# A change to a kernel

A Trainium2 kernel in raw Bass. Each change is traced through the code before it is run; then its result is given, and at the end why.

## The inputs

From the reference program:

~~~python
kernel_name = 'mk_prb_d1_jaxref_r8_0a79ff'
_drawn_inputs = setup_inputs
def setup_inputs(seed: int=0):
    np.random.seed(seed)
    _w = jnp.asarray
    def _L0_attn_setup():
        import jax, jax.numpy as jnp
        import numpy as np
        D_MODEL = 128
        N_HEADS = 16
        D_HEAD = 64
        LAMBDA_INIT = 0.8
        key = jax.random.key(seed)
        ks = jax.random.split(key, 6)
        B, S = (2, 256)
        std = 0.02
        x = jax.random.normal(ks[0], (B, S, D_MODEL), dtype=jnp.float32)
        Wq = jax.random.normal(ks[1], (D_MODEL, 2 * N_HEADS * D_HEAD), dtype=jnp.float32) * std
        Wk = jax.random.normal(ks[2], (D_MODEL, 2 * N_HEADS * D_HEAD), dtype=jnp.float32) * std
        Wv = jax.random.normal(ks[3], (D_MODEL, 2 * N_HEADS * D_HEAD), dtype=jnp.float32) * std
        Wo = jax.random.normal(ks[4], (N_HEADS * D_HEAD, D_MODEL), dtype=jnp.float32) * std
        lq1 = jnp.zeros((D_HEAD,), dtype=jnp.float32)
        lk1 = jnp.zeros((D_HEAD,), dtype=jnp.float32)
        lq2 = jnp.zeros((D_HEAD,), dtype=jnp.float32)
        lk2 = jnp.zeros((D_HEAD,), dtype=jnp.float32)
        return {'x': x, 'Wq': Wq, 'Wk': Wk, 'Wv': Wv, 'Wo': Wo, 'lq1': lq1, 'lk1': lk1, 'lq2': lq2, 'lk2': lk2}
    _L0_attn_in = _L0_attn_setup()
    def _L0_ffn_setup():
        import jax, jax.numpy as jnp
        import numpy as np
        T, Z, D_DIM = (8, 256, 128)
        N_EXP, P_SLOT, H = (64, 32, 128)
        LN_EPS = 1e-05
        key = jax.random.key(seed)
        k = jax.random.split(key, 5)
        s = 0.02
        return {'x': jax.random.normal(k[0], (T, Z, D_DIM), dtype=jnp.float32), 'phi_w': jax.random.normal(k[1], (N_EXP * P_SLOT, D_DIM), dtype=jnp.float32) * s, 'phi_b': jax.random.normal(k[2], (N_EXP * P_SLOT,), dtype=jnp.float32) * s, 'expert_w': jax.random.normal(k[3], (N_EXP, D_DIM, H), dtype=jnp.float32) * s, 'expert_b': jax.random.normal(k[4], (N_EXP, H), dtype=jnp.float32) * s}
    _L0_ffn_in = _L0_ffn_setup()
    _d = {'L0_attn_x': _L0_attn_in['x'], 'L0_attn_Wq': _L0_attn_in['Wq'], 'L0_attn_Wk': _L0_attn_in['Wk'], 'L0_attn_Wv': _L0_attn_in['Wv'], 'L0_attn_Wo': _L0_attn_in['Wo'], 'L0_attn_lq1': _L0_attn_in['lq1'], 'L0_attn_lk1': _L0_attn_in['lk1'], 'L0_attn_lq2': _L0_attn_in['lq2'], 'L0_attn_lk2': _L0_attn_in['lk2'], 'L0_ffn_phi_w': _L0_ffn_in['phi_w'], 'L0_ffn_phi_b': _L0_ffn_in['phi_b'], 'L0_ffn_expert_w': _L0_ffn_in['expert_w'], 'L0_ffn_expert_b': _L0_ffn_in['expert_b']}
    _x0 = _d['L0_attn_x']
    _d['L0_attn_x'] = jax.random.normal(jax.random.fold_in(jax.random.key(seed), 1), (16, 256, 128), dtype=_x0.dtype)
    del _x0
    return _d
def setup_inputs(seed=0):
    import zlib
    import numpy as np
    out = dict(_drawn_inputs(seed))
    spreads = {'L0_attn_lq1': (0.0, 2.0),
     'L0_attn_lk1': (0.0, 2.0),
     'L0_attn_lq2': (0.0, 0.8),
     'L0_attn_lk2': (0.0, 0.8)}
    factors = {'L0_attn_Wq': 8.0,
     'L0_attn_Wk': 8.0,
     'L0_attn_Wv': 8.0,
     'L0_attn_Wo': 8.0,
     'L0_ffn_phi_b': 64.0,
     'L0_ffn_phi_w': 8.0,
     'L0_ffn_expert_w': 8.0,
     'L0_ffn_expert_b': 55.394}
    for name, (base, spread) in spreads.items():
        noise = np.random.default_rng([zlib.crc32(name.encode()), seed]).standard_normal(out[name].shape)
        drawn = base * np.exp(spread * noise) if base else spread * noise
        out[name] = jnp.asarray(drawn.astype(out[name].dtype))
    for name, factor in factors.items():
        out[name] = (out[name] * factor).astype(out[name].dtype)
    return out
~~~

## The kernel

This version passes the check below. Parts that the changes do not touch are left out, as marked.

~~~python
from contextlib import ExitStack
import numpy as np
import concourse.bass as bass
from concourse import mybir
from concourse.alu_op_type import AluOpType as ALU
F32 = mybir.dt.float32
F32R = mybir.dt.float32r
BF16 = mybir.dt.bfloat16
ACT = mybir.ActivationFunctionType
AX = mybir.AxisListType
P = 128
NB, S, D = 16, 256, 128
NT = NB * S
NTT = NT // P
DH = 64
NH = 16
NHH = 2 * NH
G = 4
NG = NHH // G
GV = G * DH
NPAIR = NB // 2
PT = 2 * S
NU = NG * NPAIR
NV = 2 * NU
NE, NP_, NS_ = 64, 32, 2048
NST = NS_ // P
BK = 512
EB = BK // NP_
# ... lines 29 to 34 left out
ITER = NTT
EW = NE // 8
def wait(eng, sem, value):
    if value > 0:
        eng.wait_ge(sem, value)
# ... lines 40 to 49 left out
def load_projections(eng, env, g):
    raw = env["a_raw"][:].rearrange("p (n s r d) -> p n s r d", n=2, s=2, r=2)
    for n, name in enumerate(("wq", "wk")):
# ... lines 53 to 60 left out
def value_halves(env):
    for n, scale in enumerate((OUT_SCALE, env["neg_lam"][:])):
        cols = slice(n * P, (n + 1) * P)
        yield scale, env["v_raw"][:, cols], [w[:, cols] for w in env["v_w"]]
def projections_high(nc, act, env, g):
    act.wait_ge(env["a_raw_in"], 32 * (g + 1))
    nc.scalar.activation(env["a_w"][0][:], env["a_raw"][:], ACT.Copy).then_inc(env["a_hi"], 1)
# ... lines 68 to 75 left out
def values_low(nc, dve, env, g):
    for n, (scale, src, dst) in enumerate(value_halves(env)):
# ... lines 78 to 80 left out
def output_high(nc, act, env, g):
    act.wait_ge(env["wo_raw_in"], 32 * (g + 1))
    nc.scalar.activation(env["wo_w"][0][:], env["wo_raw"][:], ACT.Copy).then_inc(env["wo_hi"], 1)
# ... lines 84 to 87 left out
def setup_phase(nc, env):
    NBANK = 6
    with ExitStack() as ctx:
        def sb(name, shape, dt=F32):
            return ctx.enter_context(nc.sbuf_tensor(name, shape, dt))
        def sem(name):
            return ctx.enter_context(nc.semaphore(name))
        phi_w = sb("phi_w", [P, NST, D])
# ... lines 96 to 100 left out
        stats = sb("stats", [P, NTT, 6])
        mv = sb("mv", [P, NTT, 2])
        var = sb("var", [P, NTT])
        root = sb("root", [P, NTT])
        rstd = sb("rstd", [P, NTT])
        quot = sb("quot", [P, NTT])
        shift = sb("shift", [P, NTT])
        ps = ctx.enter_context(nc.psum_tensor("ps_setup", [P, NBANK, BK], F32))
        x_loaded = [sem(f"x_loaded{c}") for c in range(4)]
        loaded = {n: sem("loaded_" + n) for n in ("phi", "l")}
        s_const = sem("s_const")
        job_done = sem("job_done")
        hi_out = sem("hi_out")
        lo_out = sem("lo_out")
        ln_step = sem("ln_step")
        var_root = sem("var_root")
        xn_dve, xn_act = sem("xn_dve"), sem("xn_act")
        lam_step = sem("lam_step")
        lam_exp = sem("lam_exp")
# ... lines 120 to 122 left out
        QT = NTT // 4
        N_DVE = 5
        jobs = [("phi", i) for i in range(4)] + [("x", i) for i in range(8)]
        def parts(kind, i):
            return [t[:, i * BK:(i + 1) * BK] for t in (phiT if kind == "phi" else xT)]
        block = ctx.enter_context(nc.Block())
        @block.sync
        def _(sp):
# ... lines 131 to 133 left out
            for i, v in enumerate(("lq1", "lk1", "lq2", "lk2")):
# ... lines 135 to 148 left out
        def _(pool):
# ... lines 150 to 157 left out
            nc.gpsimd.memset(env["xt_acc"][:], 0.0)
        @block.scalar
        def _(act):
# ... lines 161 to 165 left out
            def take_hi(n):
                act.wait_ge(job_done, n + 1)
                nc.scalar.activation(parts(*jobs[n])[0], ps[:, n % NBANK, :], ACT.Copy).then_inc(hi_out, 1)
            act.wait_ge(ln_step, 1)
            nc.scalar.activation(root[:], var[:], ACT.Sqrt).then_inc(var_root, 1)
# ... lines 171 to 176 left out
            for t in range(4 * N_DVE, NTT):
                ins = nc.scalar.activation(x_sb[:, t, :], x_sb[:, t, :], ACT.Identity, bias=shift[:, t:t + 1],
                                           scale=rstd[:, t:t + 1])
                if t % 4 == 3:
                    ins.then_inc(xn_act, 1)
# ... lines 182 to 187 left out
        def _(dve):
            for half in range(2):
                tiles = range(half * NTT // 2, (half + 1) * NTT // 2)
                for t in tiles:
                    if t % QT == 0:
                        dve.wait_ge(x_loaded[t // QT], 16)
                    nc.vector.bn_stats(stats[:, t, :], x_sb[:, t, :])
                dve.drain()
                for t in tiles:
                    nc.vector.bn_aggr(mv[:, t, :], stats[:, t, :])
            dve.drain()
            nc.vector.tensor_scalar(var[:], mv[:, :, 1], EPS, None, ALU.add).then_inc(ln_step, 1)
# ... lines 200 to 206 left out
            nc.vector.tensor_tensor(quot[:], quot[:], var[:], ALU.mult).then_inc(ln_step, 1)
# ... lines 208 to 216 left out
            for t in range(4 * N_DVE):
                ins = nc.vector.tensor_scalar(x_sb[:, t, :], x_sb[:, t, :], mv[:, t, 0:1], rstd[:, t:t + 1],
                                              ALU.subtract, ALU.mult)
                if t % 4 == 3:
                    ins.then_inc(xn_dve, 1)
# ... lines 222 to 237 left out
        def _(pe):
            pe.wait_ge(s_const, 4)
            for n, (kind, i) in enumerate(jobs):
# ... lines 241 to 254 left out
def main_phase(nc, env):
    with ExitStack() as ctx:
        def sb(name, shape, dt=F32):
            return ctx.enter_context(nc.sbuf_tensor(name, shape, dt))
        def psum(name, banks):
            return ctx.enter_context(nc.psum_tensor(name, [P, banks, BK], F32))
        def sem(name):
            return ctx.enter_context(nc.semaphore(name))
        o_t = [sb(f"o_t{h}", [P, PT], F32R) for h in range(2)]
        qk = [sb(f"qk{q}", [P, 4, PT]) for q in range(2)]
        v_sb = [sb(f"v_sb{q}", [P, 4, GV]) for q in range(2)]
        e0 = [sb(f"e0{q}", [P, G, P]) for q in range(2)]
        e1 = [sb(f"e1{q}", [P, G, S]) for q in range(2)]
        pT = sb("pT", [P, 3, BK])
        neg_max = sb("neg_max", [P, 2, 2 * G])
        total = sb("total", [P, 2, 2 * G])
        inv = sb("inv", [P, 2, 2 * G])
        fxn = sb("fxn", [P, D])
        logit, disp = env["logit"], env["disp"]
        gmax = sb("gmax", [P, 4, EB])
        dsum = sb("dsum", [P, 4, EB])
        dinv = sb("dinv", [P, 4, EB])
        m_run = sb("m_run", [P, BK])
        c_run = sb("c_run", [P, BK])
        ps_tu, ps_s, ps_t, ps_o = psum("ps_tu", 2), psum("ps_s", 3), psum("ps_t", 2), psum("ps_o", 1)
        free_banks = [ps_s[:, 0, :], ps_s[:, 1, :], ps_s[:, 2, :], ps_t[:, 0, :]]
        xs_in, fx_in, bias_in = env["xs_in"], env["fx_in"], env["bias_in"]
        fxn_in = sem("fxn_in")
        qk_mm, v_mm, lg_mm, xt_mm, t_mm, av_mm, wo_mm = (
            sem(n) for n in ("qk_mm", "v_mm", "lg_mm", "xt_mm", "t_mm", "av_mm", "wo_mm"))
        s_mm = [sem(f"s_mm{k}") for k in range(3)]
        odd_half = sem("odd_half")
        qk_dve, qk_act, v_out, lg_out, xt_out, t_out, o_hi, o_lo, wo_out = (
            sem(n) for n in ("qk_dve", "qk_act", "v_out", "lg_out", "xt_out", "t_out", "o_hi", "o_lo", "wo_out"))
        max_done, exp_done, inv_done, norm_done = (sem(n) for n in ("max_done", "exp_done", "inv_done", "norm_done"))
        g_done, d_sub, d_exp, d_sum, d_inv, d_norm = (
# ... lines 291 to 304 stand in the diff
        P_BANK = (0, 1, "t0", "t1")
        V_BANK = (0, 1)
        T_BANK = ("t0", "t1", "s2")
        WO_BANK, LG_BANK = "t0", 0
        c_stored = [[sem(f"c_stored{r}{j}") for j in range(4)] for r in range(2)]
        SB = (1, 2, 0)
        def xt_bank(t, j):
            return j % 2 if t == LAST else 1
        def slot_of(i):
            return 2 * (i % 2) + i // 2
        def bank_of(buf, t, j):
            return buf[:, (t % 2) * NS_ + j * BK:(t % 2) * NS_ + (j + 1) * BK]
        def by_expert(ap):
# ... lines 318 to 321 left out
        xT, phiT, o_acc, xt_acc = env["xT"], env["phiT"], env["o_acc"], env["xt_acc"]
# ... lines 323 to 327 left out
        def run(step):
            for it in range(ITER + 2):
# ... lines 330 to 332 left out
        def _(sp):
            def load_xs(unit, q, pair):
                if not live(unit, NU):
# ... lines 336 to 339 left out
            def load_tile(it):
                if live(it, NTT):
                    wait(sp, xt_mm, 4 * it)
                    wait(sp, lg_mm, 4 * (it + 1))
                if live(it + 1, NTT):
                    for h in range(2):
                        sp.dma_start(f32(fx[h][:]), f32(xT[h][:, (it + 1) * P:(it + 2) * P])).then_inc(fx_in, 16)
                if live(it, NTT):
                    sp.dma_start(fxn[:], x_sb[:, it, :]
                                 ).then_inc(fxn_in, 16)
            def store_weights(t, j):
                if live(t, NTT):
                    sp.wait_ge(c_exp, 4 * t + j + 1)
                    sp.dma_start(c_dram[t, j], bank_of(logit, t, j)).then_inc(c_stored[t % 2][j], 16)
            def iteration(it, kk, g):
                load_xs(2 * it + 2, 0, (2 * kk + 2) % NPAIR)
                store_weights(*back(it, 0, 6))
                store_weights(*back(it, 1, 6))
                if live(g + 1, NG):
# ... lines 359 to 367 left out
                store_weights(*back(it, 2, 6))
                store_weights(*back(it, 3, 6))
                load_tile(it)
            for it in range(ITER - 1):
                iteration(it, it % PER, it // PER)
            for q in range(2):
                sp.wait_ge(xs_in[q], 16 * NU)
            sp.wait_ge(fx_in, 32 * NTT)
            def load_experts(c):
                sp.dma_start(expert_weights(env, EW * c, EW), env["expert_w"][EW * c:EW * (c + 1)].rearrange(
                    "n d h -> d n h")).then_inc(env["ew_in"], 16)
            for c in range(7):
                load_experts(c)
            for n in range(2):
                load_weights(sp, env, n)
            iteration(ITER - 1, (ITER - 1) % PER, (ITER - 1) // PER)
            sp.wait_ge(fxn_in, 16 * NTT)
            load_experts(7)
            sp.wait_ge(xt_mm, 4 * LAST)
            per_tile = env["expert_b"].rearrange("(t r) h -> r t h", r=4)
# ... lines 388 to 395 stand in the diff
        @block.tensor
        def _(pe):
            last_use = {}
            def take_bank(b, by, count):
                if b in last_use:
                    wait(pe, *last_use[b])
                last_use[b] = (by, count)
                return BANKS[b]
            def transposes(v, q, k):
                if k == 0:
                    pe.wait_ge(norm_done, v + 1)
                bank = take_bank(T_BANK[k], t_out, 3 * v + k + 1)
                for i in range(4):
# ... lines 409 to 416 left out
            def scores(v, j, unit):
# ... lines 418 to 421 left out
                def head(i, tile):
                    rows, c0 = slice((i % 2) * DH, (i % 2 + 1) * DH), b * S
                    queries = qk[q][rows, i // 2, c0 + tile * P:c0 + (tile + 1) * P]
                    keys = qk[q][rows, 2 + i // 2, c0:c0 + (tile + 1) * P]
                    if tile == 0:
                        out = ps_s[:, 0, i * P:(i + 1) * P]
                    else:
                        out = ps_s[:, 1 + i % 2, (i // 2) * S:(i // 2 + 1) * S]
# ... lines 430 to 445 left out
            def logits(t, j):
                pe.wait_ge(fx_in, 32 * (t + 1))
                out = take_bank(LG_BANK, lg_out, 4 * t + j + 1)
                product3(pe, out, fx[0][:], fx[1][:], phiT[0][:, j * BK:(j + 1) * BK],
                         phiT[1][:, j * BK:(j + 1) * BK]).then_inc(lg_mm, 1)
            def dispatch(t, j):
# ... lines 452 to 454 left out
                out = take_bank(xt_bank(t, j), xt_out, 4 * t + j + 1)
                pe.matmul(out, fxn[:], bank_of(disp, t, j), start=True, stop=True).then_inc(xt_mm, 1)
            def output(v, j, unit):
# ... lines 458 to 462 left out
                for part in range(3):
                    for i in range(G) if part == 2 else (2 * part, 2 * part + 1):
                        rows, cols = slice((i % 2) * DH, (i % 2 + 1) * DH), slice(i * DH, (i + 1) * DH)
                        if part < 2:
                            mm = pe.matmul(ps_o[rows, 0, b * S:(b + 1) * S], v_sb[q][:, 2 * b, cols],
                                           pT[:, part, (i % 2) * S:(i % 2 + 1) * S],
                                           start=(b == 0 and part == 0), stop=False, skip_group_check=True)
# ... lines 470 to 482 left out
            def make_v(unit, q, g, half, b):
# ... lines 484 to 487 left out
                for i in range(2):
                    w = slice((2 * half + i) * P, (2 * half + i + 1) * P)
                    mm = product3(pe, out[:, i * GV:(i + 1) * GV], xs[q][0][:, w], xs[q][1][:, w], v_w[0][:], v_w[1][:])
                mm.then_inc(v_mm, 1)
            def times_wo(unit, g, b):
                pe.wait_ge(env["wo_hi"], g + 1)
                pe.wait_ge(env["wo_lo"], g + 1)
                pe.wait_ge(o_hi, unit + 1)
                pe.wait_ge(o_lo, unit + 1)
                out = take_bank(b, wo_out, unit + 1)
                product3(pe, out, wo_w[0][:], wo_w[1][:], o_t[0][:], o_t[1][:]).then_inc(wo_mm, 1)
            def step(it, j, g, kk):
                v = 4 * it + j
                unit = 2 * it + j // 2
                if live(v - 2, NV):
                    for k in range(3):
                        transposes(v - 2, j % 2, k)
                if j % 2 == 1:
                    if live(unit + 1, NU):
                        for i in range(G):
                            project(unit + 1, (j // 2 + 1) % 2, g + 1 if (kk, j) == (PER - 1, 3) else g, i, P_BANK[i])
                else:
                    if live(unit, NU):
                        for half in range(2):
                            make_v(unit, (j // 2) % 2, g, half, V_BANK[half])
                    if live(unit - 2, NU) and v != NV + 2:
                        times_wo(unit - 2, g - 1 if kk == 0 else g, WO_BANK)
                if live(v, NV):
                    scores(v, j, unit)
                if v == NV + 1:
                    dispatch(LAST, 1)
                if live(v - 2, NV):
                    output(v - 2, (j + 2) % 4, unit - 1)
                if live(it, NTT):
# ... lines 522 to 546 stand in the diff
                        mm = pe.matmul(free_banks[c][NP_ * r:NP_ * (r + 1), (t % 4) * P:(t % 4 + 1) * P],
                                       xhT[:, t * P + NP_ * r:t * P + NP_ * (r + 1)],
                                       expert_weights(env, e, 1)[:, 0, :], start=True, stop=True,
                                       skip_group_check=True)
                mm.then_inc(y_mm, 1)
        @block.scalar
        def _(act):
            def transposed_out(v, q, k):
                if live(v, NV):
                    act.wait_ge(t_mm, 3 * v + k + 1)
                    wait(act, av_mm, v)
                    nc.scalar.activation(pT[:, k, :], BANKS[T_BANK[k]], ACT.Copy).then_inc(t_out, 1)
            def softmax_exp(v, j):
# ... lines 560 to 563 left out
                for n, k in enumerate(SB):
                    for i in range(G if k == 0 else 2):
# ... lines 566 to 570 left out
                        ins = nc.scalar.activation(dst, dst, ACT.Exp,
                                                   bias=neg_max[:, q, c:c + 1], scale=-1.0, accum_out=total[:, q, c:c + 1])
                    ins.then_inc(exp_done, 1)
            def take_v(unit, j, half):
                if live(unit, NU):
                    act.wait_ge(v_mm, 2 * unit + half + 1)
                    wait(act, av_mm, 2 * (unit - 1))
                    nc.scalar.activation(v_sb[(j // 2) % 2][:, 2 * half:2 * half + 2, :],
                                         BANKS[V_BANK[half]].rearrange("p (t n) -> p t n", t=2),
                                         ACT.Copy).then_inc(v_out, 1)
            def take_keys(unit, q, i, b):
                act.wait_ge(qk_mm, G * unit + i + 1)
                nc.scalar.activation(qk[q][:, i, :], BANKS[b], ACT.Copy).then_inc(qk_act, 1)
            def step(it, j, g, kk):
                v = 4 * it + j
                unit = 2 * it + j // 2
                if j % 2 == 0:
                    if live(unit - 2, NU):
                        act.wait_ge(av_mm, 2 * (unit - 1))
                        wait(act, wo_mm, unit - 2)
                        nc.scalar.activation(o_t[0][:], ps_o[:, 0, :], ACT.Copy).then_inc(o_hi, 1)
# ... lines 592 to 596 left out
                elif live(unit + 1, NU):
# ... lines 598 to 600 left out
                if live(t, NTT):
                    act.wait_ge(c_sub, 4 * t + jj + 1)
                    bank = bank_of(logit, t, jj)
                    nc.scalar.activation(bank, bank, ACT.Exp).then_inc(c_exp, 1)
                t, jj = back(it, j, 1)
                if live(t, NTT):
                    act.wait_ge(d_sub, 4 * t + jj + 1)
                    bank = bank_of(disp, t, jj)
                    nc.scalar.activation(bank, bank, ACT.Exp).then_inc(d_exp, 1)
                if live(v, NV):
                    softmax_exp(v, j)
                if live(g + 1, NG) and (kk, j) == (PER - 1, 1):
                    act.wait_ge(qk_mm, G * NPAIR * (g + 1))
                    projections_high(nc, act, env, g + 1)
                if live(g + 1, NG) and (kk, j) == (PER - 1, 2):
                    act.wait_ge(v_mm, 2 * NPAIR * (g + 1))
                    values_high(nc, act, env, g + 1)
                if live(g, NG) and (kk, j) == (0, 2) and g > 0:
                    act.wait_ge(wo_mm, NPAIR * g)
                    output_high(nc, act, env, g)
# ... lines 621 to 633 stand in the diff
                    nc.scalar.activation(part, part, ACT.Tanh).then_inc(th, 1)
                else:
                    for t in range(4 * c, 4 * c + 4):
# ... lines 637 to 647 stand in the diff
        def _(dve):
            def bank_max(v, j):
                q = j % 2
                for n, k in enumerate(SB):
                    dve.wait_ge(s_mm[k], v + 1)
                    if n == 0:
                        wait(dve, exp_done, 3 * (v - 1))
                    heads, width, here = (G, P, mask[:, P:S]) if k == 0 else (2, S, mask[:])
                    c = 0 if k == 0 else G + 2 * (k - 1)
                    for i in range(heads):
                        part = ps_s[:, k, i * width:(i + 1) * width]
                        dst = e0[q][:, i, :] if k == 0 else e1[q][:, 2 * (k - 1) + i, :]
                        nc.vector.tensor_tensor_reduce(out=dst, in0=part, in1=here, scale=-1.0, scalar=HIGHEST,
# ... lines 661 to 666 left out
            def next_queries(it, j, i):
                unit = 2 * it + j // 2 + 1
                if live(unit, NU):
                    take_queries(unit, (j // 2 + 1) % 2, i, P_BANK[i])
            def take_slots(t, j):
                if live(t, NTT):
                    dve.wait_ge(xt_mm, 4 * t + j + 1)
                    wait(dve, xt_out, 4 * (t - 1) + j + 1)
                    acc = xt_acc[:, j * BK:(j + 1) * BK]
                    nc.vector.tensor_tensor(acc, BANKS[xt_bank(t, j)], acc, ALU.add).then_inc(xt_out, 1)
            def inverse(v, q):
                if live(v, NV):
# ... lines 679 to 681 left out
            def take_logits(t, j):
# ... lines 683 to 685 left out
                if t >= 2:
                    dve.wait_ge(c_bank, 3 * (t - 2) + max(j, 1))
                    dve.wait_ge(c_stored[t % 2][j], 16 * (t // 2))
                nc.vector.tensor_tensor(bank_of(logit, t, j), BANKS[LG_BANK],
                                        bias[:, j * BK:(j + 1) * BK], ALU.add).then_inc(lg_out, 1)
            def group_max(t, j):
# ... lines 692 to 694 left out
                nc.vector.tensor_reduce(gmax[:, j, :], by_expert(bank_of(logit, t, j)), AX.X,
                                        ALU.max).then_inc(g_done, 1)
            def slot_max(t, j):
                if live(t, NTT) and j > 0:
                    wait(dve, m_bank, 3 * t + j - 1)
                    wait(dve, m_done, t)
                    before = bank_of(logit, t, 0) if j == 1 else m_run[:]
                    nc.vector.tensor_tensor(m_run[:], before, bank_of(logit, t, j), ALU.max).then_inc(m_bank, 1)
            def slot_max_end(t):
                if live(t, NTT):
# ... lines 705 to 709 left out
            def dispatch_sum(t, j):
                if live(t, NTT):
                    dve.wait_ge(d_exp, 4 * t + j + 1)
                    nc.vector.tensor_reduce(dsum[:, j, :], by_expert(bank_of(disp, t, j)), AX.X,
                                            ALU.add).then_inc(d_sum, 1)
            def dispatch_inverse(t, j):
                if live(t, NTT):
# ... lines 717 to 720 left out
            def slot_sum(t):
                if live(t, NTT):
                    dve.wait_ge(c_bank, 3 * (t + 1))
                    wait(dve, c_sum, t)
                    nc.vector.tensor_reduce(c_all[:, t * NP_:(t + 1) * NP_],
                                            by_expert(c_run[:]).rearrange("p e s -> p s e"), AX.X,
                                            ALU.add).then_inc(c_sum, 1)
            def slot_inverse(t):
                if live(t, NTT):
                    dve.wait_ge(c_sum, t + 1)
                    part = c_all[:, t * NP_:(t + 1) * NP_]
                    nc.vector.reciprocal(part, part).then_inc(c_inv, 1)
            def take_wo(unit, b):
                dve.wait_ge(wo_mm, unit + 1)
                wait(dve, wo_out, unit)
                o = o_acc[:, (unit % NPAIR) * PT:(unit % NPAIR + 1) * PT]
                nc.vector.tensor_tensor(o, BANKS[b], o, ALU.add).then_inc(wo_out, 1)
            def step(it, j, g, kk):
# ... lines 739 to 741 left out
                if j % 2 == 1:
# ... lines 743 to 747 left out
                    if live(g + 1, NG) and (kk, j) == (PER - 1, 3):
                        values_low(nc, dve, env, g + 1)
                    if live(g, NG) and (kk, j) == (0, 3) and g > 0:
                        output_low(nc, dve, env, g)
                else:
                    if live(unit - 2, NU):
                        dve.wait_ge(o_hi, unit - 1)
                        nc.vector.tensor_tensor(o_t[1][:], ps_o[:, 0, :], f32(o_t[0][:]), ALU.subtract
                                                ).then_inc(o_lo, 1)
                    dispatch_sum(*back(it, j, 2))
                    dispatch_inverse(*back(it, j, 2))
                    slot_max(*back(it, j, 1))
                    if live(unit - 2, NU) and v != NV + 2:
                        take_wo(unit - 2, WO_BANK)
                if live(v, NV):
                    bank_max(v, j)
                if live(g + 1, NG) and (kk, j) == (PER - 1, 2):
                    projections_low(nc, dve, env, g + 1)
# ... lines 766 to 774 stand in the diff
                take_slots(it - 1, j)
                if live(it, NTT):
                    group_max(it, j)
# ... lines 778 to 792 stand in the diff
            dve.drain()
            nc.vector.tensor_scalar(var[:], mv[:, :, 1], EPS, None, ALU.add).then_inc(ln2, 1)
            dve.wait_ge(root_done, 1)
            nc.vector.reciprocal(quot[:], root[:]).then_inc(ln2, 1)
            dve.wait_ge(ln2, 2)
            nc.vector.tensor_tensor(quot[:], quot[:], var[:], ALU.mult).then_inc(ln2, 1)
            dve.wait_ge(ln2, 3)
            nc.vector.tensor_tensor(quot[:], quot[:], root[:], ALU.add).then_inc(ln2, 1)
            dve.wait_ge(ln2, 4)
            nc.vector.tensor_scalar(quot[:], quot[:], 0.5, None, ALU.mult).then_inc(ln2, 1)
            dve.wait_ge(ln2, 5)
            nc.vector.reciprocal(rstd[:], quot[:]).then_inc(ln2, 1)
            dve.wait_ge(ln2, 6)
            nc.vector.scalar_tensor_tensor(out=shift[:], in0=mv[:, :, 0], scalar=-1.0, in1=rstd[:], op0=ALU.mult,
                                           op1=ALU.mult).then_inc(ln2, 1)
            for t in range(NDVE):
                ins = nc.vector.tensor_scalar(xslot[:, t, :], xslot[:, t, :], mv[:, t, 0:1], rstd[:, t:t + 1],
# ... lines 810 to 832 stand in the diff
        def _(pool):
            def step(it, j, g, kk):
                v = 4 * it + j
                t, jj = back(it, j, 1)
                if live(t, NTT):
                    pool.wait_ge(g_done, 4 * t + jj + 1)
                    wait(pool, xt_mm, 4 * (t - 2) + jj + 1)
                    nc.gpsimd.tensor_tensor(by_expert(bank_of(disp, t, jj)), by_expert(bank_of(logit, t, jj)),
                                            gmax[:, jj, :].unsqueeze(2).to_broadcast([P, EB, NP_]),
                                            ALU.subtract).then_inc(d_sub, 1)
                if live(v - 1, NV):
                    q = (j + 1) % 2
                    pool.wait_ge(inv_done, v)
# ... lines 846 to 849 left out
                def add_banks():
                    t, jj = back(it, j, 7)
                    if live(t, LAST) and jj > 0:
                        pool.wait_ge(c_exp, 4 * t + jj + 1)
                        wait(pool, c_bank, 3 * t + jj - 1)
                        wait(pool, c_sum, t)
                        so_far = bank_of(logit, t, 0) if jj == 1 else c_run[:]
                        nc.gpsimd.tensor_tensor(c_run[:], so_far, bank_of(logit, t, jj), ALU.add).then_inc(c_bank, 1)
                if it < ITER:
                    add_banks()
                t, jj = back(it, j, 2)
                if live(t, NTT):
                    pool.wait_ge(d_inv, 4 * t + jj + 1)
                    bank = by_expert(bank_of(disp, t, jj))
                    nc.gpsimd.tensor_tensor(bank, bank, dinv[:, jj, :].unsqueeze(2).to_broadcast([P, EB, NP_]),
                                            ALU.mult).then_inc(d_norm, 1)
                if it >= ITER:
                    add_banks()
                t, jj = back(it, j, 5)
                if live(t, NTT):
                    pool.wait_ge(m_done, t + 1)
                    bank = by_expert(bank_of(logit, t, jj))
# ... lines 872 to 882 stand in the diff
    return place[:, at:at + count * D].rearrange("p (n d) -> p n d", d=D)
def normalise(eng, env, c, i):
    part = env["c_back"][c % len(env["c_back"])][:, i, :].rearrange("p (e s) -> p e s", s=NP_)
    t = 4 * (c // 4) + i
    return eng.tensor_tensor(part, part, env["c_all"][:, t * NP_:(t + 1) * NP_].unsqueeze(1)
                             .to_broadcast([P, EB, NP_]), ALU.mult)
def load_weights(eng, env, n):
    p, j = divmod(n, 4)
    q = n % len(env["c_back"])
    eng.dma_start(env["c_back"][q], env["c_dram"][4 * p:4 * p + 4, j].rearrange("t p n -> p t n")
                  ).then_inc(env["c_back_in"][q], 16)
def combine_phase(nc, env):
    with ExitStack() as ctx:
        def sb(name, shape, dt=F32):
            return ctx.enter_context(nc.sbuf_tensor(name, shape, dt))
        def psum(name, banks):
            return ctx.enter_context(nc.psum_tensor(name, [P, banks, BK], F32))
        def sem(name):
            return ctx.enter_context(nc.semaphore(name))
# ... lines 902 to 904 left out
        NC = NST * NPAIR
        c_hi, c_lo = (sb(n, [P, R, BK], F32R) for n in ("c_hi", "c_lo"))
        fin = sb("fin", [P, PT])
        xres = sb("xres", [P, 2, 4, D])
        res = sb("res", [P, 2, 4, D])
        ps_c, ps_y, ps_f = psum("ps_c", RL), psum("ps_y", 2), psum("ps_f", 1)
        by_dve, ct_mm, c_high, c_low, y_mm, fin_done, f_mm, res_done = (
            sem(n) for n in ("by_dve", "ct_mm", "c_high", "c_low", "y2_mm", "fin_done", "f_mm",
                             "res_done"))
        x_in = [sem("x_in0"), sem("x_in1")]
        stored = [sem("stored0"), sem("stored1")]
        ident, y_t, o_acc = env["ident"], env["y_t"], env["o_acc"]
        c_back, c_back_in, by_pool = env["c_back"], env["c_back_in"], env["by_pool"]
        NB_ = len(c_back)
        x_pair = env["x"].rearrange("(n t p) d -> n p t d", p=P, t=4)
# ... lines 920 to 926 stand in the diff
        @block.sync
        def _(sp):
            def exchange(p):
                if p < NPAIR:
                    wait(sp, res_done, p - 1)
                    sp.dma_start(xres[:, p % 2], x_pair[p]).then_inc(x_in[p % 2], 16)
# ... lines 933 to 940 stand in the diff
                    load_weights(sp, env, n)
                if (n - NB_) % 4 == 2:
                    exchange((n - NB_) // 4)
            exchange(NPAIR)
            for q in range(2):
# ... lines 946 to 952 stand in the diff
                ins.then_inc(by_pool, 1)
        @block.tensor
        def _(pe):
            def untranspose(p):
                pe.wait_ge(fin_done, p + 1)
                wait(pe, res_done, p)
                for i in range(4):
                    mm = pe.transpose(ps_f[:, 0, i * P:(i + 1) * P], fin[:, i * P:(i + 1) * P], ident[:])
                mm.then_inc(f_mm, 1)
            def turn(n):
                c, st = divmod(n, 4)
                if st == 0:
                    pe.wait_ge(by_pool, c + 1)
                    wait(pe, by_dve, shared(c + 1))
                wait(pe, c_low, n - RL + 1)
                for i in range(4):
                    mm = pe.transpose(ps_c[:, n % RL, i * P:(i + 1) * P], c_back[c % NB_][:, i, st * P:(st + 1) * P],
                                      ident[:])
                mm.then_inc(ct_mm, 1)
            def mix(n):
                p, st = divmod(n, NST)
# ... lines 974 to 976 left out
                product3(pe, ps_y[:, p % 2, :], y_t[0][:, st, :], y_t[1][:, st, :], c_hi[:, n % R, :],
                         c_lo[:, n % R, :], start=(st == 0), stop=(st == NST - 1)).then_inc(y_mm, 1)
            for n in range(NC + LAG):
# ... lines 980 to 983 left out
                if n % NST == 8 and n > NST:
                    untranspose(n // NST - 1)
            untranspose(NPAIR - 1)
        @block.scalar
        def _(act):
            for n in range(NC):
                act.wait_ge(ct_mm, n + 1)
                wait(act, y_mm, n - R + 1)
                nc.scalar.activation(c_hi[:, n % R, :], ps_c[:, n % RL, :], ACT.Copy).then_inc(c_high, 1)
        @block.vector
        def _(dve):
# ... lines 995 to 1000 left out
            def finish(p):
                dve.wait_ge(y_mm, NST * (p + 1))
# ... lines 1003 to 1005 left out
            for n in range(NC):
                p, st = divmod(n, NST)
                c = n // 4 + 1
                if n % 4 == 0 and shares(c):
                    dve.wait_ge(c_back_in[c % NB_], 16 * (c // NB_ + 1))
                    normalise(nc.vector, env, c, 3).then_inc(by_dve, 1)
                dve.wait_ge(c_high, n + 1)
                wait(dve, y_mm, n - R + 1)
# ... lines 1014 to 1021 left out
def shared_buffers(nc, ctx, env):
    def sb(name, shape, dt=F32):
        return ctx.enter_context(nc.sbuf_tensor(name, shape, dt))
# ... lines 1025 to 1032 left out
    env["bias"] = sb("bias", [P, NS_])
# ... lines 1034 to 1036 left out
def build(nc, x, wq, wk, wv, wo, lq1, lk1, lq2, lk2, phi_w, phi_b, expert_w, expert_b, out):
    with ExitStack() as ctx:
        def sb(name, shape, dt=F32):
            return ctx.enter_context(nc.sbuf_tensor(name, shape, dt))
        env = dict(x=x.rearrange("b s d -> (b s) d"), wq=wq, wk=wk, wv=wv, wo=wo, lq1=lq1, lk1=lk1, lq2=lq2, lk2=lk2,
                   phi_w=phi_w, phi_b=phi_b, expert_w=expert_w, expert_b=expert_b,
                   out=out.rearrange("b s d -> (b s) d"))
        def sem(name):
            return ctx.enter_context(nc.semaphore(name))
        for name in ("a_raw_in", "v_raw_in", "wo_raw_in", "a_hi", "a_lo", "v_hi", "v_lo", "wo_hi", "wo_lo", "fx_in",
                     "bias_in"):
            env[name] = sem(name)
        env["xs_in"] = [sem("xs_in0"), sem("xs_in1")]
        env["c_dram"] = nc.dram_tensor("c_scratch", [NTT, 4, P, BK], F32, kind="Internal").ap()
        env["ident"] = sb("ident", [P, P])
        xn = env["xn"] = sb("xn", [P, NTT, D])
        xT = env["xT"] = [sb(f"xT{h}", [P, NT], F32R) for h in range(2)]
        phiT = env["phiT"] = [sb(f"phiT{h}", [P, NS_], F32R) for h in range(2)]
        logit = env["logit"] = sb("logit", [P, 2 * NS_])
        disp = env["disp"] = sb("disp", [P, 2 * NS_])
        env["o_acc"] = sb("o_acc", [P, NT])
        env["xt_acc"] = sb("xt_acc", [P, NS_])
        env["c_all"] = sb("c_all", [P, NTT * NP_])
        for name in ("ew_in", "eb_in", "by_pool"):
            env[name] = sem(name)
        env["c_back_in"] = [sem(f"c_back_in{q}") for q in range(4)]
        span = EW * D
        rows = xn[:].rearrange("p t d -> p (t d)")
        env["ew"] = [(f32(xT[h][:]), n * span) for h in range(2) for n in range(2)] + [(rows, n * span) for n in range(4)]
# ... lines 1066 to 1076 stand in the diff
def kernel(**inputs):
    import concourse.bacc as bacc
    from concourse.bass_utils import run_bass_kernel_spmd as run
    nc = bacc.Bacc("TRN2", target_bir_lowering=False, num_devices=1)
    arrays, args = {}, []
    for name in _INS:
        a = np.ascontiguousarray(inputs[name])
        arrays[f"in_{name}"] = a
        args.append(nc.dram_tensor(f"in_{name}", a.shape, mybir.dt.from_np(a.dtype), kind="ExternalInput").ap())
    out = nc.dram_tensor("out_dram", (NB, S, D), F32, kind="ExternalOutput").ap()
    build(nc, *args, out)
    r = run(nc, [arrays], core_ids=[0])
    return r.results[0]["out_dram"]
~~~

## The check

Each version is built for the chip and then run in the instruction-level simulator with its race detector on. The run must end, and the outputs must be finite and agree with the reference within bounds. A version can fail by a data race, a semaphore race, a deadlock, NaN or inf, wrong values, a read of memory that it has not written, or a refusal by the build. The simulator fills memory that was never written with NaN and refuses most reads of bytes that still belong to an earlier tile. The race detector takes semaphore waits and drains, with what follows from them, as order. Queue order serves between TensorE's matmuls and transposes, except in the row-tile case below; on another engine it does not order a compute instruction's write after an earlier compute instruction's read, whatever the distance. It also counts as data races, when nothing orders them, two engines on one PSUM bank and 32-partition quadrant, reads included; two matmuls from different row tiles of one tiling mode into one bank and quadrant; and two Pool instructions in which different Q7 cores both read or both write the same 16 partitions, the cores being counted from each operand's start partition. A wait on an engine's compute instruction covers its earlier compute instructions. Most reads of SBUF or PSUM bytes last written under another tensor's name are refused, padding included.

## Change 1, to the kernel above

~~~diff
--- before.py
+++ after.py
@@ -291,14 +291,16 @@
             sem(n) for n in ("g_done", "d_sub", "d_exp", "d_sum", "d_inv", "d_norm"))
         m_bank, m_done, c_sub, c_exp, c_bank, c_sum, c_inv = (
             sem(n) for n in ("m_bank", "m_done", "c_sub", "c_exp", "c_bank", "c_sum", "c_inv"))
-        clip_done, xs_mm, xs_out, ln2, root_done, xhat, th = (
-            sem(n) for n in ("clip_done", "xs_mm", "xs_out", "ln2", "root_done", "xhat", "th"))
+        xs_mm, xs_out, ln2, root_done, xhat, th = (
+            sem(n) for n in ("xs_mm", "xs_out", "ln2", "root_done", "xhat", "th"))
         xh_mm, xh_out, y_mm, y_out, y_hi = (sem(n) for n in ("xh_mm", "xh_out", "y_mm", "y_out", "y_hi"))
         stats = sb("stats2", [P, NST, 6])
         mv = sb("mv2", [P, NST, 2])
         var, root, quot, rstd, shift = (sb(n, [P, NST]) for n in ("var2", "root2", "quot2", "rstd2", "shift2"))
+        warm = sb("warm", [P, 1])
         xslot, xhT = qk[0][:].rearrange("p a (t d) -> p (a t) d", d=D), qk[1][:].rearrange("p a n -> p (a n)")
         NQ = NST // 4
+        QUARTERS = (2, 3, 0, 1)
         NDVE = NST // 2
         LAST = NTT - 1
         BANKS = {0: ps_tu[:, 0, :], 1: ps_tu[:, 1, :], "t0": ps_t[:, 0, :], "t1": ps_t[:, 1, :], "s2": ps_s[:, 2, :]}
@@ -388,8 +390,16 @@
             for r in range(4):
                 sp.dma_start(env["eb"][NP_ * r:NP_ * (r + 1)], per_tile[r].partition_broadcast(NP_)
                              ).then_inc(env["eb_in"], 16)
-            for n in range(4 * NTT - 6, 4 * NTT):
+            sp.wait_ge(xt_mm, 4 * NTT)
+            load_weights(sp, env, 2)
+            for n in range(4 * NTT - 6, 4 * LAST):
                 store_weights(n // 4, n % 4)
+            for j in range(4):
+                sp.wait_ge(c_stored[0][j], 16 * (NTT // 2))
+            sp.wait_ge(c_bank, 3 * LAST)
+            load_weights(sp, env, 3)
+            for j in range(4):
+                store_weights(LAST, j)
             for r in range(2):
                 for j in range(4):
                     sp.wait_ge(c_stored[r][j], 16 * (NTT // 2))
@@ -522,25 +532,24 @@
                     logits(it, j)
                 if live(it - 1, NTT) and v != NV + 1:
                     dispatch(it - 1, j)
-                if v == NV + 3:
-                    times_wo(NU - 1, NG - 1, WO_BANK)
             for i in range(G):
                 project(0, 0, 0, i, i % 2)
             run(step)
             for c in range(NQ):
-                pe.wait_ge(clip_done, c + 1)
+                pe.wait_ge(xt_out, 4 * LAST + c + 1)
                 for t in range(4 * c, 4 * c + 4):
                     mm = pe.transpose(free_banks[c][:, (t % 4) * P:(t % 4 + 1) * P], xt_acc[:, t * P:(t + 1) * P],
                                       ident[:])
                 mm.then_inc(xs_mm, 1)
-            for c in range(NQ):
-                pe.wait_ge(th, c + 1)
+            times_wo(NU - 1, NG - 1, WO_BANK)
+            for n, c in enumerate(QUARTERS):
+                pe.wait_ge(th, n + 1)
                 for t in range(4 * c, 4 * c + 4):
                     mm = pe.transpose(free_banks[c][:, (t % 4) * P:(t % 4 + 1) * P], xslot[:, t, :], ident[:])
                 mm.then_inc(xh_mm, 1)
             pe.wait_ge(env["ew_in"], 16 * (NE // EW))
-            for c in range(NQ):
-                pe.wait_ge(xh_out, c + 1)
+            for n, c in enumerate(QUARTERS):
+                pe.wait_ge(xh_out, n + 1)
                 for t in range(4 * c, 4 * c + 4):
                     for r in range(4):
                         e = 4 * t + r
@@ -621,13 +630,11 @@
             for i in (2, 3):
                 take_keys(0, 0, i, i % 2)
             run(step)
-            for c in range(NQ):
-                act.wait_ge(xs_mm, c + 1)
-                nc.scalar.activation(xslot[:, 4 * c:4 * c + 4, :], free_banks[c], ACT.Copy).then_inc(xs_out, 1)
             act.wait_ge(ln2, 1)
             nc.scalar.activation(root[:], var[:], ACT.Sqrt).then_inc(root_done, 1)
+            nc.scalar.activation(warm[:], var[:, 0:1], ACT.Tanh)
             act.wait_ge(ln2, 7)
-            for c in range(NQ):
+            for c in QUARTERS:
                 part = xslot[:, 4 * c:4 * c + 4, :]
                 if 4 * c < NDVE:
                     act.wait_ge(xhat, c + 1)
@@ -637,11 +644,11 @@
                         ins = nc.scalar.activation(xslot[:, t, :], xslot[:, t, :], ACT.Tanh, bias=shift[:, t:t + 1],
                                                    scale=rstd[:, t:t + 1])
                     ins.then_inc(th, 1)
-            for c in range(NQ):
-                act.wait_ge(xh_mm, c + 1)
+            for n, c in enumerate(QUARTERS):
+                act.wait_ge(xh_mm, n + 1)
                 nc.scalar.activation(xhT[:, c * BK:(c + 1) * BK], free_banks[c], ACT.Copy).then_inc(xh_out, 1)
-            for c in range(NQ):
-                act.wait_ge(y_out, c + 1)
+            for n, c in enumerate(QUARTERS):
+                act.wait_ge(y_out, n + 1)
                 part = slice(4 * c, 4 * c + 4)
                 nc.scalar.activation(env["y_t"][0][:, part, :], env["eb"][:, part, :], ACT.Copy).then_inc(y_hi, 1)
         @block.vector
@@ -766,9 +773,9 @@
                 if j == 0:
                     slot_max_end(it - 1)
                 if j == 3:
-                    if it < ITER + 1:
+                    if it < ITER:
                         slot_sum(it - 2)
-                if j == 0:
+                if j == 0 and it < ITER + 1:
                     slot_inverse(it - 3)
                 if live(it, NTT):
                     take_logits(it, j)
@@ -778,15 +785,16 @@
             for i in range(2):
                 take_queries(0, 0, i, i % 2)
             run(step)
-            take_wo(NU - 1, WO_BANK)
-            for c in range(NQ):
-                dve.wait_ge(xt_out, 4 * LAST + c + 1)
-                part = xt_acc[:, c * BK:(c + 1) * BK]
-                nc.vector.tensor_scalar(part, part, -33000.0, 65000.0, ALU.max, ALU.min).then_inc(clip_done, 1)
-            for t in range(NST):
-                if t % 4 == 0:
-                    dve.wait_ge(xs_out, t // 4 + 1)
-                nc.vector.bn_stats(stats[:, t, :], xslot[:, t, :])
+            for c in range(NQ + 1):
+                if c < NQ:
+                    dve.wait_ge(xs_mm, c + 1)
+                    nc.vector.tensor_scalar(xslot[:, 4 * c:4 * c + 4, :],
+                                            free_banks[c].rearrange("p (t d) -> p t d", t=4), -33000.0, 65000.0,
+                                            ALU.max, ALU.min).then_inc(xs_out, 1)
+                if c > 0:
+                    dve.wait_ge(xs_out, c)
+                    for t in range(4 * c - 4, 4 * c):
+                        nc.vector.bn_stats(stats[:, t, :], xslot[:, t, :])
             dve.drain()
             for t in range(NST):
                 nc.vector.bn_aggr(mv[:, t, :], stats[:, t, :])
@@ -810,23 +818,29 @@
                                               ALU.subtract, ALU.mult)
                 if t % 4 == 3:
                     ins.then_inc(xhat, 1)
+            take_wo(NU - 1, WO_BANK)
+            slot_sum(LAST - 1)
             for j in range(1, 4):
                 dve.wait_ge(c_exp, 4 * LAST + j + 1)
+                dve.wait_ge(c_sum, LAST)
                 wait(dve, c_bank, 3 * LAST + j - 1)
                 so_far = bank_of(logit, LAST, 0) if j == 1 else c_run[:]
                 nc.vector.tensor_tensor(c_run[:], so_far, bank_of(logit, LAST, j), ALU.add).then_inc(c_bank, 1)
+            slot_inverse(LAST - 1)
             slot_sum(LAST)
             dve.wait_ge(env["eb_in"], 64)
             eb, y_t = env["eb"], env["y_t"]
-            for c in range(NQ + 1):
-                if c < NQ:
-                    dve.wait_ge(y_mm, c + 1)
+            for n in range(NQ + 1):
+                if n < NQ:
+                    c = QUARTERS[n]
+                    dve.wait_ge(y_mm, n + 1)
                     part = slice(4 * c, 4 * c + 4)
                     nc.vector.tensor_tensor(eb[:, part, :], free_banks[c].rearrange("p (t h) -> p t h", t=4),
                                             eb[:, part, :], ALU.add).then_inc(y_out, 1)
-                if c > 0:
-                    dve.wait_ge(y_hi, c)
-                    part = slice(4 * c - 4, 4 * c)
+                if n > 0:
+                    c = QUARTERS[n - 1]
+                    dve.wait_ge(y_hi, n)
+                    part = slice(4 * c, 4 * c + 4)
                     nc.vector.tensor_tensor(y_t[1][:, part, :], eb[:, part, :], f32(y_t[0][:, part, :]), ALU.subtract)
             slot_inverse(LAST)
         @block.gpsimd
@@ -872,11 +886,11 @@
                     nc.gpsimd.tensor_tensor(bank, bank, m_all[:, t % 2 * NP_:(t % 2 + 1) * NP_].unsqueeze(1)
                                             .to_broadcast([P, EB, NP_]), ALU.subtract).then_inc(c_sub, 1)
             run(step)
-            for c in range(2):
-                pool.wait_ge(env["c_back_in"][c], 16)
-                for i in range(4):
-                    ins = normalise(nc.gpsimd, env, c, i)
-                ins.then_inc(env["by_pool"], 1)
+            pool.wait_ge(c_bank, 3 * NTT)
+            pool.wait_ge(env["c_back_in"][0], 16)
+            for i in range(4):
+                ins = normalise(nc.gpsimd, env, 0, i)
+            ins.then_inc(env["by_pool"], 1)
 def expert_weights(env, first, count):
     place, at = env["ew"][first // EW]
     at += (first % EW) * D
@@ -920,7 +934,7 @@
         out_pair = env["out"].rearrange("(n t p) d -> n p t d", p=P, t=4)
         NG_ = 4 * NPAIR
         def shares(c):
-            return 2 <= c < NG_ and c % 4 > 0
+            return c < NG_ and c % 4 > 0
         def shared(c):
             return sum(shares(k) for k in range(c))
         block = ctx.enter_context(nc.Block())
@@ -933,8 +947,6 @@
                 if p > 0:
                     sp.wait_ge(res_done, p)
                     sp.dma_start(out_pair[p - 1], res[:, (p - 1) % 2]).then_inc(stored[(p - 1) % 2], 16)
-            for n in range(2, NB_):
-                load_weights(sp, env, n)
             for n in range(NB_, 4 * NPAIR + NB_):
                 if n < 4 * NPAIR:
                     sp.wait_ge(ct_mm, 4 * (n - NB_ + 1))
@@ -946,7 +958,7 @@
                 sp.wait_ge(stored[q], 16 * NPAIR // 2)
         @block.gpsimd
         def _(pool):
-            for c in range(2, NG_):
+            for c in range(1, NG_):
                 pool.wait_ge(c_back_in[c % NB_], 16 * (c // NB_ + 1))
                 for i in range(3 if shares(c) else 4):
                     ins = normalise(nc.gpsimd, env, c, i)
@@ -1066,11 +1078,11 @@
         env["eb"] = disp[:, 0:NS_].rearrange("p (t d) -> p t d", d=D)
         env["y_t"] = [phiT[h][:].rearrange("p (t d) -> p t d", d=D) for h in range(2)]
         env["c_back"] = [f32(xT[h][:, NT // 2:NT]).rearrange("p (t n) -> p t n", t=4) for h in range(2)]
+        env["c_back"] += [buf.rearrange("p (t n) -> p t n", t=4) for buf in (disp[:, NS_:2 * NS_], logit[:, 0:NS_])]
         with ExitStack() as inner:
             shared_buffers(nc, inner, env)
             setup_phase(nc, env)
             main_phase(nc, env)
-        env["c_back"] += [sb(f"c_back{q}", [P, 4, BK])[:] for q in range(2, 4)]
         combine_phase(nc, env)
 _INS = ["L0_attn_x", "L0_attn_Wq", "L0_attn_Wk", "L0_attn_Wv", "L0_attn_Wo", "L0_attn_lq1", "L0_attn_lk1",
         "L0_attn_lq2", "L0_attn_lk2", "L0_ffn_phi_w", "L0_ffn_phi_b", "L0_ffn_expert_w", "L0_ffn_expert_b"]
~~~

### Trace

1. Hunks in order.
   - Names: `clip_done` goes; `warm` [P,1] and `QUARTERS = (2, 3, 0, 1)` are new.
   - SP: loads n=2 and n=3 move into the main phase, and the last stores are split at tile LAST.
   - PE: slot transposes wait on `xt_out`; `times_wo(NU - 1, ...)` moves behind them; later loops follow `QUARTERS`.
   - ACT: the four copies into `xslot` go; a Tanh into `warm` is added; loops are reordered.
   - DVE: `slot_sum(30)` and `slot_inverse(30)` are deferred; the clip reads `free_banks[c]` and writes `xslot`; `take_wo(NU - 1)` moves behind the normalisation.
   - Pool: one normalise (c=0) in the main phase, behind `c_bank` 96.
   - Combine: `shares(1)` is now true, the n=2,3 loads are removed, and Pool starts at c=1.
   - build: `c_back[2]` is `disp[:, NS_:]` and `c_back[3]` is `logit[:, 0:NS_]`.

2. Constants: NTT = ITER = 32, LAST = 31, NG = 8, NPAIR = 8, NU = 64, NV = 128, NQ = 4, NST = 16, NDVE = 8. `warm` is written by ACT from `var`, which `ln2` >= 1 covers, and no printed line reads it. Its growth is a few bytes.

3. Load n=2 into `disp` half 1. Is anyone still using that half? Tile 31 is odd, so it owns half 1. `sp.wait_ge(xt_mm, 4 * NTT)` is 128, the last dispatch, whose operand came through exp, sum, inverse and Pool multiply. All uses precede the matmul. `eb` occupies half 0, so it does not overlap. The DRAM source is tiles 0..3, bank 2. SP has earlier waited on `c_exp` for tile 29 and above; behind that stands `take_logits` with `dve.wait_ge(c_stored[t % 2][j], 16 * (t // 2))`, so the early stores have landed. Closed.

4. Load n=3 into `logit` half 0, tile 30's half. In iteration 31 the stores are linear 118..121; the loop then stores 122 and 123, i.e. (30,2) and (30,3). Each `c_stored[0][j]` then reaches 16 stores, 256, which equals `16 * (NTT // 2)`. `c_bank` >= 93 covers Pool's additions for tile 30: `add_banks` has t < 31, three increments per tile. DVE's own `c_bank` increments need 93 first, so no other increment can meet this wait. Closed.

5. Can SP's wait for `xt_mm` 128 deadlock against postponed stores? `take_logits(31, j)` needs `c_stored[1][j]` >= 240, fifteen odd tiles up to 29, already issued. `fxn` for tile 31 is loaded in `load_tile(31)`, earlier on SP. No cycle.

6. Deferred sums. `slot_sum(it - 2)` with it < 32 ends at tile 29. `slot_sum(LAST - 1)` waits `c_bank` 93 and brings `c_sum` to 31. The next loop's `dve.wait_ge(c_sum, LAST)` protects `c_run` from being overwritten under that read. Inverses end at 29 in the loop, then 30, then 31. Counts agree.

7. Slot transposes c=0..3 on PE go to s0, s1, s2 and t0, since `free_banks = [ps_s[:, 0, :], ps_s[:, 1, :], ps_s[:, 2, :], ps_t[:, 0, :]]`. `xt_out` >= 125..128 covers DVE's accumulation. DVE's last `bank_max` is v=127, before those accumulations; ACT's reads of the T banks are counted in `t_out`. Then DVE waits `xs_mm` >= c+1 and clips straight out of PSUM. Its one tensor input is PSUM and its output is fp32 SBUF, which is legal.

8. The moved `times_wo(NU - 1, NG - 1, WO_BANK)` follows transpose group c=3. `WO_BANK` is "t0", and `BANKS["t0"]` is `ps_t[:, 0, :]`, the same bank as `free_banks[3]`. Does anything make PE wait until DVE has clipped c=3 out of t0?
   - `wo_hi` and `wo_lo` >= 8 concern the weights.
   - `o_hi` and `o_lo` >= 64: unit - 2 = 63 gives unit 65, it=32, j=2, v=130. Both increments happen inside `run(step)`, ahead of every clip on DVE's queue.
   - `take_bank("t0", wo_out, 64)` waits on `last_use["t0"]`. The slot transposes index `free_banks` directly and do not record themselves. The last recorded user is `transposes(127, ..., 0)` at v=129, giving (`t_out`, 3*127+1 = 382), long met. The v=130 `times_wo` is excluded by `v != NV + 2`.

   So none of these is `xs_out` >= 4.

9. By hand: PE finishes group c=3, `xs_mm` becomes 4, and PE goes on to write t0 with the Wo product. DVE on `xs_mm` >= 4 starts `tensor_scalar` reading `free_banks[3]`, all quadrants of t0. Neither waits for the other. The Trainium skill's PSUM page says a TensorE write and a VectorE read on one bank and quadrant at once collide, and such accesses must be ordered by a semaphore. Overwritten slots would also be clipped wrongly. In the old text `times_wo` came before the transposes, and `take_wo` came before the clips that raised `clip_done`, so the dropped wait carried this order.

10. The other side of the bank: DVE's `take_wo(NU - 1, WO_BANK)` now comes after the two xhat quarters. Is t0 kept for it? PE's next loop takes c=2 at n=0 and c=3 at n=1, the latter waiting `th` >= 2. ACT serves c=2 and c=3 first; these have 4c = 8 and 12, not below NDVE, so they wait only on `ln2` >= 7 and not on `xhat`. PE can therefore transpose into t0 before `take_wo` has read it. No wait on `wo_out` 64 stands between. A second unordered pair on the same bank.

11. Remaining places. `y_mm`, `xh_mm`, `y_out` and `y_hi` are counted by n while banks follow c; producers and consumers use the same `QUARTERS` order. Pool's c=0 normalise is behind `c_bank` 96, a DVE increment that comes after inverses 0..3 on that queue. For c=1, combine's DVE loop at n=0 computes c = 1, raises `by_dve` to 1, and `shared(2)` is 1; Pool's i covers 0..2. Combine resumes loading at n=4, matching four buffers. Consistent.

12. Forecast: the buffer reuse and the counts hold, but bank t0 has two unordered pairs. The first met, on every schedule, is DVE's clip of c=3 against PE's moved Wo product, since no printed wait orders them; next come the quarter-3 transpose and `take_wo`. The race detector should report a PSUM data race before any output is compared.

Verdict before the run: it fails with a data race (chance of passing: 4 in 100).

### Result

The version failed with a data race.

~~~text
PsumBankConflict: PSUM bank conflict (core 0): DVE READ(ps_t) and the earlier PE WRITE(ps_t) both use PSUM bank 5, partitions 0-31, and nothing orders them: the earlier instruction is PE instruction #5888 and engine DVE is only synchronized with PE instructions through #5885.
Prior Instruction I-9881 :  PE Matmult out=[dt.float32@ps_t_set:[[1024, 128], [1, 512]]] in=[dt.float32r@o_t0_set:[[512, 128], [1, 512]], dt.float32r@wo_w1_set:[[128, 128], [1, 128]]] start_tensor_calc=False stop_tensor_calc=True tile_size=(128, 128) tile_position=(0, 0)  update:S[wo_mm]++1
Current Instruction I-19847 : DVE TensorScalarPtr wait:S[xs_mm]>=4 out=[dt.float32@qk0_set+1536:[[2048, 128], [1, 512]]] in=[dt.float32@ps_t_set:[[1024, 128], [1, 512]], -33000, 65000] op0=AluOpType.max reverse0=False op1=AluOpType.min reverse1=False apply_transpose=False is_tensor_scalar_addr=False is_scalar_tensor_tensor=False is_tensor_tensor_scan=False negate_second_output=False  update:S[xs_out]++1
~~~

## Trying a fix

Steps 8 and 9: I-9881, PE's moved Wo product, writes `ps_t` bank 5 unordered against DVE's I-19847, the clip on `xs_mm` >= 4. PE must wait for `xs_out` 4. Step 10's second pair needs `wo_out` 64 before quarter 3's transpose.

~~~diff
--- before.py
+++ after.py
@@ -542,7 +542,10 @@
                                       ident[:])
                 mm.then_inc(xs_mm, 1)
+            pe.wait_ge(xs_out, NQ)
             times_wo(NU - 1, NG - 1, WO_BANK)
             for n, c in enumerate(QUARTERS):
                 pe.wait_ge(th, n + 1)
+                if c == 3:
+                    pe.wait_ge(wo_out, NU)
                 for t in range(4 * c, 4 * c + 4):
                     mm = pe.transpose(free_banks[c][:, (t % 4) * P:(t % 4 + 1) * P], xslot[:, t, :], ident[:])
~~~

The fourth clip raises `xs_out` to 4, and `take_wo(63)` raises `wo_out` to 64, so both uses of t0 end before PE rewrites it. Neither wait closes a cycle: the clips need only `xs_mm`, and the normalisation before `take_wo` needs only ACT's root. No memory is added. What remains is a fault hidden in the reused buffers or the reordered tail; the printed counts agree, so that risk is moderate. Chance of passing: 85 in 100.

The patched version passed the check.

The pass confirms that both waits can be met and that the detector finds no unordered pair left; the patched version was not run on a chip. The patch cures the fault and keeps every part of the change. It gives up the overlap of the Wo product with the fourth clip, and quarter 3's transpose now waits for `take_wo`. The second wait was not tested alone, so its need rests on the code.

## Why change 1 failed

The deciding rule is that two engines on one PSUM bank and quadrant need an order; it is in the check and on the Trainium skill's PSUM page. Before the change, the Wo product preceded the slot transposes, and `take_wo` preceded the clips whose `clip_done` released them. A chip would be exposed too: that page says the hardware does not arbitrate and colliding reads return wrong data. Not run on a chip.

The trace in hindsight. Steps 8 and 9 decided it, by the real cause, and they hold when recounted. The message confirms step 9's pair. Step 10's second pair, the quarter-3 transpose against `take_wo`, is real by the code, but no message named it, and the patched version orders it in the same try. The pass supports the closings in steps 3 to 6 and 11 under this check. Step 7's claim on the T banks leans on `t_out` waits that likely stand in left-out lines.

To carry over. When an access to a PSUM bank is moved past other accesses to that bank, resolve every alias to its physical bank and check that any two engines on one bank and quadrant are still ordered, reads included, above all where some accesses bypass the helper that records bank use.
